# A change to a kernel

A Trainium2 kernel in Tile for eight cores. Each change is traced through the code before it is run; then its result is given, and at the end why.

## The inputs

From the reference program:

~~~python
kernel_name = 'mk_macaron_d1_jaxref_r8_b2c473'
_drawn_inputs = setup_float32
def setup_float32(seed: int=0):
    np.random.seed(seed)
    _w = jnp.asarray
    def _L0_attn_setup():
        import jax, jax.numpy as jnp
        import numpy as np
        HIDDEN = 512
        HEAD_DIM = 128
        N_Q_HEADS = 32
        N_KV_HEADS = 8
        SLIDING_WINDOW = 128
        ROPE_THETA = 10000.0
        BATCH, SEQ = (1, 256)
        def _rope(t, pos):
            d = t.shape[-1]
            half = d // 2
            inv_freq = ROPE_THETA ** (-jnp.arange(half, dtype=jnp.float32) / half)
            ang = pos[:, None].astype(jnp.float32) * inv_freq[None, :]
            cos = jnp.cos(ang)[None, :, None, :]
            sin = jnp.sin(ang)[None, :, None, :]
            t1, t2 = (t[..., :half], t[..., half:])
            return jnp.concatenate([t1 * cos - t2 * sin, t1 * sin + t2 * cos], axis=-1)
        key = jax.random.key(0)
        ks = jax.random.split(key, 5)
        w_scale = HIDDEN ** (-0.5)
        return {'x': jax.random.normal(ks[0], (BATCH, SEQ, HIDDEN), jnp.float32), 'wq': jax.random.normal(ks[1], (HIDDEN, N_Q_HEADS * HEAD_DIM), jnp.float32) * w_scale, 'wk': jax.random.normal(ks[2], (HIDDEN, N_KV_HEADS * HEAD_DIM), jnp.float32) * w_scale, 'wv': jax.random.normal(ks[3], (HIDDEN, N_KV_HEADS * HEAD_DIM), jnp.float32) * w_scale, 'wo': jax.random.normal(ks[4], (N_Q_HEADS * HEAD_DIM, HIDDEN), jnp.float32) * w_scale}
    _L0_attn_in = _L0_attn_setup()
    def _L0_ffn_setup():
        import jax, jax.numpy as jnp
        import numpy as np
        B, S, D, O, E, R = (2, 512, 512, 512, 8, 16)
        TOP_K = 2
        SCALING = 32.0 / 16.0
        key = jax.random.key(0)
        k = jax.random.split(key, 6)
        x = jax.random.normal(k[0], (B, S, D), dtype=jnp.float32)
        W_base = jax.random.normal(k[1], (O, D), dtype=jnp.float32) * 0.02
        b_base = jax.random.normal(k[2], (O,), dtype=jnp.float32) * 0.02
        W_router = jax.random.normal(k[3], (E, D), dtype=jnp.float32) * 0.01
        lora_A = jax.random.normal(k[4], (E, R, D), dtype=jnp.float32) * (1.0 / np.sqrt(D))
        lora_B = jax.random.normal(k[5], (E, O, R), dtype=jnp.float32) * 0.02
        return {'x': x, 'W_base': W_base, 'b_base': b_base, 'W_router': W_router, 'lora_A': lora_A, 'lora_B': lora_B}
    _L0_ffn_in = _L0_ffn_setup()
    _d = {'L0_attn_x': _L0_attn_in['x'], 'L0_attn_wq': _L0_attn_in['wq'], 'L0_attn_wk': _L0_attn_in['wk'], 'L0_attn_wv': _L0_attn_in['wv'], 'L0_attn_wo': _L0_attn_in['wo'], 'L0_ffn_W_base': _L0_ffn_in['W_base'], 'L0_ffn_b_base': _L0_ffn_in['b_base'], 'L0_ffn_W_router': _L0_ffn_in['W_router'], 'L0_ffn_lora_A': _L0_ffn_in['lora_A'], 'L0_ffn_lora_B': _L0_ffn_in['lora_B']}
    _x0 = _d['L0_attn_x']
    _d['L0_attn_x'] = jax.random.normal(jax.random.fold_in(jax.random.key(0), 1), (4, 256, 512), dtype=_x0.dtype)
    del _x0
    return _d
def setup_float32(seed=0):
    import zlib
    import numpy as np
    out = dict(_drawn_inputs(seed))
    spreads = {}
    factors = {}
    for name, (base, spread) in spreads.items():
        noise = np.random.default_rng([zlib.crc32(name.encode()), seed]).standard_normal(out[name].shape)
        drawn = base * np.exp(spread * noise) if base else spread * noise
        out[name] = jnp.asarray(drawn.astype(out[name].dtype))
    for name, factor in factors.items():
        out[name] = (out[name] * factor).astype(out[name].dtype)
    return out
def setup_inputs():
    return {k: jnp.asarray(v).astype(jnp.bfloat16) for k, v in setup_float32(0).items()}
~~~

## The kernel

This version passes the check below.

~~~python
import numpy as np
from concourse import bass, mybir
from concourse.masks import make_identity
from concourse.libnrt import (
    PhysicalAddress,
    get_dma_mask_from_physical,
    logical_to_physical_core_id,
)
F32 = mybir.dt.float32
BF16 = mybir.dt.bfloat16
U32 = mybir.dt.uint32
U16 = mybir.dt.uint16
ALU = mybir.AluOpType
ACTF = mybir.ActivationFunctionType
AX = mybir.AxisListType
POOL = mybir.EngineType.Pool
D = 512
NH = 16
NG = 4
EPS = 1e-5
NEG = -1.0e30
def input_shard_spec():
    b = ("core_a", "core_b")
    return {
        "L0_attn_x": (b, None, None),
        "L0_attn_wq": (None, "hbm"),
        "L0_attn_wk": (None, "hbm"),
        "L0_attn_wv": (None, "hbm"),
        "L0_attn_wo": ("hbm", None),
    }
def _bf16(a):
    import ml_dtypes
    return np.ascontiguousarray(a).astype(ml_dtypes.bfloat16)
def _tables():
    half = 64
    inv = 10000.0 ** (-np.arange(half, dtype=np.float64) / half)
    ang = np.arange(256, dtype=np.float64)[None, :] * inv[:, None]
    cos = np.concatenate([np.cos(ang), np.cos(ang)], 0)
    sin = np.concatenate([np.sin(ang), -np.sin(ang)], 0)
    sm = 128 ** -0.5
    i = np.arange(128)
    low = i[None, :] <= i[:, None]
    rope = np.concatenate([cos, sin, cos * sm, sin * sm], 1)
    masks = np.concatenate([np.ones((128, 128)), low.T.astype(np.float64), np.where(low, 0.0, NEG)], 1)
    return _bf16(np.concatenate([rope, masks], 1)), (~low).astype(np.uint16)
def _phys(arm, rank):
    base = arm.logical - arm.logical % 8
    return logical_to_physical_core_id(base + rank, arm.node_id_4, trn_type="TRN2")
def _route(arm, src, dst):
    ps, pd = _phys(arm, src), _phys(arm, dst)
    return PhysicalAddress.from_phys(pd), get_dma_mask_from_physical(ps, pd)
def kernel(tc, ins, outs):
    from contextlib import ExitStack
    nc = tc.nc
    x_d = ins["L0_attn_x"]
    wq_d, wk_d, wv_d, wo_d = (ins["L0_attn_" + n] for n in ("wq", "wk", "wv", "wo"))
    wb_d, bb_d, wr_d = ins["L0_ffn_W_base"], ins["L0_ffn_b_base"], ins["L0_ffn_W_router"]
    la_d, lb_d = ins["L0_ffn_lora_A"], ins["L0_ffn_lora_B"]
    out = outs[0]
    tabs, mask_u = _tables()
    tab_t = nc.inline_tensor(tabs, name="rope_and_masks")
    msk_t = nc.inline_tensor(mask_u, name="prev_mask")
    with ExitStack() as st:
        sb = st.enter_context(tc.sbuf_pool(name="sb", bufs=1))
        wk_ = st.enter_context(tc.sbuf_pool(name="work", bufs=2))
        ps = st.enter_context(tc.psum_pool(name="ps", bufs=1))
        def work(shape, dt, tag, bufs=None):
            kw = {} if bufs is None else {"bufs": bufs}
            return wk_.tile(shape, dt, tag=tag, name=tag, **kw)
        def psum(shape, tag, dt=F32):
            return ps.tile(shape, dt, tag=tag, name=tag, bufs={"q": 2, "s": 2, "t": 1, "o": 1, "y": 1, "f": 1}[tag])
        fin = [sb.tile([128, 3, n], BF16, name=f"fin{i}") for i, n in enumerate((D, D // 2, D // 2))]
        rcv = [sb.tile([128, D], BF16, name=f"rcv{t}") for t in range(2)]
        idn = sb.tile([128, 128], BF16, name="idn")
        hot = sb.tile([128, 256], BF16, name="hot")
        nc.vector.memset(hot[:], 0.5)
        make_identity(nc, idn[:])
        for f in fin:
            nc.vector.memset(f[:], 0.0)
        cc = st.enter_context(
            tc.collective(
                replica_groups=[list(range(8))],
                shared_outs=[fin[0][:], fin[1][:], fin[2][:], rcv[0][:], rcv[1][:]],
                sems=5,
            )
        )
        x_sb = sb.tile([128, 2, D], BF16, name="x_sb")
        wb_sb = sb.tile([128, 4, D], BF16, name="wb_sb")
        la_sb = sb.tile([128, D], BF16, name="la_sb")
        wr_sb = sb.tile([8, D], BF16, name="wr_sb")
        bb_bc = sb.tile([128, D], BF16, name="bb_bc")
        lb_sb = sb.tile([128, 4, 8, 16], BF16, name="lb_sb")
        ctab = sb.tile([128, 4 * 256 + 3 * 128], BF16, name="ctab")
        msk = sb.tile([128, 128], U16, name="msk")
        wk_sb = sb.tile([128, 4, D], BF16, name="wk_sb")
        wv_sb = sb.tile([128, 4, D], BF16, name="wv_sb")
        wq_sb = sb.tile([128, 4, 2048], BF16, name="wq_sb")
        wo_sb = sb.tile([128, NH, D], BF16, name="wo_sb")
        def load_wq(q):
            nc.sync.dma_start(
                out=wq_sb[:, :, q * 512 : (q + 1) * 512],
                in_=wq_d[:, q * 512 : (q + 1) * 512].rearrange("(k p) n -> p k n", p=128),
            )
        def load_wo(q):
            nc.sync.dma_start(
                out=wo_sb[:, q * 4 : (q + 1) * 4, :],
                in_=wo_d[q * 512 : (q + 1) * 512, :].rearrange("(h p) n -> p h n", p=128),
            )
        nc.sync.dma_start(out=x_sb[:, 0, :], in_=x_d[0, 0:128, :])
        nc.sync.dma_start(out=la_sb[:], in_=la_d[:, :, :].rearrange("e r d -> (e r) d"))
        nc.sync.dma_start(out=wb_sb[:], in_=wb_d[:, :].rearrange("(c p) d -> p c d", p=128))
        nc.sync.dma_start(out=bb_bc[:], in_=bb_d[:].rearrange("(a o) -> a o", a=1).to_broadcast([128, D]))
        nc.sync.dma_start(out=x_sb[:, 1, :], in_=x_d[0, 128:256, :])
        for c in range(4):
            nc.sync.dma_start(out=lb_sb[:, c], in_=lb_d[:, c * 128 : (c + 1) * 128, :].rearrange("e p r -> p e r"))
        nc.sync.dma_start(out=wk_sb[:], in_=wk_d[:, :].rearrange("(k p) n -> p k n", p=128))
        nc.sync.dma_start(out=ctab[:], in_=tab_t[:, :])
        load_wq(0)
        nc.sync.dma_start(out=wv_sb[:], in_=wv_d[:, :].rearrange("(k p) n -> p k n", p=128))
        load_wq(1)
        load_wq(2)
        load_wo(0)
        nc.sync.dma_start(out=msk[:], in_=msk_t[:, :])
        load_wq(3)
        load_wo(1)
        load_wo(2)
        load_wo(3)
        def bcast(a, n):
            return a.rearrange("p (o s) -> p o s", o=1).to_broadcast([128, n, a.shape[-1]])
        def rope_tab(j, t):
            return ctab[:, j * 256 + t * 128 : j * 256 + (t + 1) * 128]
        ONELOW, ADDM = ctab[:, 1024:1280], ctab[:, 1280:1408]
        IDN = idn[:]
        nc.gpsimd.dma_start(out=wr_sb[:], in_=wr_d[:, :])
        nc.scalar.preload_act_table_set("natural_log_exp_and_others")
        iota = sb.tile([128, 8], F32, name="iota")
        nc.gpsimd.iota(iota[:], [[1, 8]], base=0, channel_multiplier=0, allow_small_or_imprecise_dtypes=True)
        cb = sb.tile([128, 2], F32, name="cb")
        nc.vector.memset(cb[:, 0:1], EPS)
        nc.vector.memset(cb[:, 1:2], 1.0)
        wbT = sb.tile([128, 4, D], BF16, name="wbT")
        aT = sb.tile([128, 4, 136], BF16, name="aT")
        bT = sb.tile([128, D], BF16, name="bT")
        bh = sb.tile([128, D], F32, name="bh")
        def keep_warm(n, cols=256, bank="y"):
            pt = psum([128, 512], bank)
            for _ in range(n):
                nc.tensor.matmul(pt[:, 0:cols], hot[:, 0:128], hot[:, 0:cols], start=True, stop=True)
        def stats(src, tag):
            mv = moments(src, tag)
            return mv, rstd(mv, tag)
        def moments(src, tag):
            s6 = work([128, 6], F32, "s6" + tag)
            mv = work([128, 2], F32, "mv" + tag)
            nc.vector.bn_stats(s6[:], src)
            nc.vector.bn_aggr(mv[:], s6[:])
            return mv
        def rstd(mv, tag):
            rs = work([128, 1], F32, "rs" + tag)
            nc.scalar.activation(rs[:], mv[:, 1:2], ACTF.Ln, bias=cb[:, 0:1])
            nc.scalar.activation(rs[:], rs[:], ACTF.Exp, scale=-0.5)
            return rs
        def transpose_z(z, dst, banks, first=0):
            n = 4 // len(banks)
            for b, tag in enumerate(banks):
                pt = psum([128, n, 128], tag, BF16)
                for k in range(n):
                    c = (b * n + k) * 128
                    nc.tensor.transpose(pt[:, k, :], z[:, c : c + 128], IDN)
                (nc.vector.tensor_copy if b != first else nc.scalar.copy)(dst[:, b * n : (b + 1) * n], pt[:])
        class Ffn:
            def __init__(self, xin, xbias, xout, tag, banks):
                self.xin, self.xbias, self.xout, self.tag = xin, xbias, xout, tag
                self.bz, self.bh, self.bt, self.bb = banks
            def stat(self):
                self.moments()
                self.rstd()
            def moments(self):
                self.mv = moments(self.xin, self.tag)
            def rstd(self):
                self.rs = rstd(self.mv, self.tag)
            def center(self):
                self.z = work([128, D], BF16, "z", bufs=3)
                nc.vector.tensor_scalar(self.z[:], self.xin, self.mv[:, 0:1], None, ALU.subtract)
            def norm(self, first=0):
                self.zT = work([128, 4, 128], BF16, "zT")
                transpose_z(self.z, self.zT[:], self.bz, first)
            def route(self):
                self.ph = ph = psum([128, 136], self.bh)
                for k in range(4):
                    nc.tensor.matmul(ph[:], self.zT[:, k, :], aT[:, k, :], start=k == 0, stop=k == 3)
            def top2(self):
                ph = self.ph
                lg = work([128, 8], F32, "lg")
                mx = work([128, 8], F32, "mx")
                mi = work([128, 8], U32, "mi")
                mf = work([128, 2], F32, "mf")
                dl = work([128, 1], F32, "dl")
                w1 = work([128, 1], F32, "w1")
                e2 = work([128, 8], F32, "e2")
                df = work([128, 8], F32, "df")
                we = work([128, 8], F32, "we")
                nc.vector.tensor_copy(lg[:], ph[:, 128:136])
                nc.vector.max(mx[:], lg[:])
                nc.vector.tensor_sub(dl[:], mx[:, 1:2], mx[:, 0:1])
                self.r = lg, mx, mi, mf, w1, e2, df, we
                self.dl = dl
            def soft(self):
                w1 = self.r[4]
                nc.scalar.activation(w1[:], self.dl[:], ACTF.Exp, scale=self.rs[:])
                nc.scalar.activation(w1[:], w1[:], ACTF.Ln, bias=cb[:, 1:2])
                nc.scalar.activation(w1[:], w1[:], ACTF.Exp, scale=-1.0)
            def gate(self, between=None):
                lg, mx, mi, mf, w1, e2, df, we = self.r
                nc.vector.max_index(mi[:], mx[:], lg[:])
                if between:
                    between()
                nc.vector.tensor_copy(mf[:], mi[:, 0:2])
                nc.vector.tensor_scalar(e2[:], iota[:], mf[:, 1:2], None, ALU.is_equal)
                nc.vector.scalar_tensor_tensor(df[:], iota[:], mf[:, 0:1], e2[:], ALU.is_equal, ALU.subtract)
            def weigh(self):
                ph = self.ph
                lg, mx, mi, mf, w1, e2, df, we = self.r
                nc.vector.scalar_tensor_tensor(we[:], df[:], w1[:], e2[:], ALU.mult, ALU.add)
                self.hw = hw = work([128, 8, 16], BF16, "hw")
                nc.vector.tensor_mul(
                    hw[:],
                    ph[:, 0:128].rearrange("p (e r) -> p e r", e=8),
                    we[:].rearrange("p (e o) -> p e o", o=1).to_broadcast([128, 8, 16]),
                )
            def base(self, ks=range(4)):
                if 0 in ks:
                    self.pb = psum([128, D], self.bb)
                for k in ks:
                    nc.tensor.matmul(self.pb[:], self.zT[:, k, :], wbT[:, k, :], start=k == 0, stop=False)
            def lora(self):
                self.lora_turn()
                self.lora_copy()
            def lora_turn(self):
                self.pt = psum([128, 128], self.bt, BF16)
                nc.tensor.transpose(self.pt[:], self.hw[:].rearrange("p e r -> p (e r)"), IDN)
            def lora_copy(self):
                self.hT = work([128, 128], BF16, "hT")
                nc.scalar.copy(self.hT[:], self.pt[:])
            def base_half(self, i):
                pb = psum([128, 256], "q")
                for k in range(4):
                    nc.tensor.matmul(pb[:], self.zT[:, k, :], wbT[:, k, i * 256 : i * 256 + 256], start=k == 0, stop=False)
                return pb
            def finish_half(self, i, pb):
                cols = slice(i * 256, i * 256 + 256)
                nc.tensor.matmul(pb[:], self.hT[:], bT[:, cols], start=False, stop=True)
                nc.vector.scalar_tensor_tensor(x3h[i][:], pb[:], self.rs[:], self.xbias[:, cols], ALU.mult, ALU.add)
            def finish(self):
                nc.tensor.matmul(self.pb[:], self.hT[:], bT[:], start=False, stop=True)
                nc.vector.scalar_tensor_tensor(self.xout, self.pb[:], self.rs[:], self.xbias, ALU.mult, ALU.add)
        x1 = [sb.tile([128, D], F32, name=f"x1_{t}") for t in range(2)]
        x2 = [sb.tile([128, D], F32, name=f"x2_{t}") for t in range(2)]
        x3 = [sb.tile([128, D], BF16, name="x3_0"), None]
        xb = [sb.tile([128, D], F32, name=f"xb_{t}") for t in range(2)]
        xc = [sb.tile([128, D], F32, name=f"xc_{t}") for t in range(2)]
        z2T = [sb.tile([128, 4, 128], BF16, name=f"z2T_{t}") for t in range(2)]
        kr = [sb.tile([128, NG, 128], BF16, name=f"kr_{t}") for t in range(2)]
        v0 = sb.tile([128, D], BF16, name="v0")
        dv = sb.tile([128, D], BF16, name="dv")
        n2 = {}
        mv2 = {}
        def stat2(t):
            mv2[t] = moments(x1[t][:], "n")
        def rstd2(t):
            n2[t] = mv2[t], rstd(mv2[t], "n")
        z2 = {}
        def center2(t):
            mv, rs = n2[t]
            z2[t] = work([128, D], BF16, "z", bufs=3)
            nc.vector.tensor_scalar(z2[t][:], x1[t][:], mv[:, 0:1], rs[:], ALU.subtract, ALU.mult)
        def norm2(t, banks):
            transpose_z(z2[t], z2T[t][:], banks)
        class Rope:
            def __init__(self, t, dst, tab):
                self.cos, self.sin = bcast(rope_tab(tab, t), 4), bcast(rope_tab(tab + 1, t), 4)
                self.dst = dst
            def evac(self, pq):
                self.qb = work([128, 4, 128], BF16, "qb", bufs=3)
                nc.scalar.copy(self.qb[:], pq[:])
            def low(self, eng):
                self.rb = work([128, 4, 128], BF16, "rb", bufs=3)
                eng.tensor_mul(self.rb[0:64], self.qb[64:128], self.sin[64:128])
            def high(self, eng):
                eng.tensor_mul(self.rb[64:128], self.qb[0:64], self.sin[0:64])
            def cosine(self):
                self.ra = work([128, 4, 128], BF16, "ra", bufs=3)
                nc.vector.tensor_mul(self.ra[:], self.qb[:], self.cos)
            def add(self):
                nc.vector.tensor_add(self.dst, self.ra[:], self.rb[:])
        def project(pq, w, c0, t, heads):
            for hh in heads:
                c = c0 + hh * 128
                for k in range(4):
                    nc.tensor.matmul(pq[:, hh, :], w[:, k, c : c + 128], z2T[t][:, k, :], start=k == 0, stop=k == 3)
        rk = [Rope(t, kr[t][:], 2) for t in range(2)]
        def K(t, bank):
            pk = psum([128, 4, 128], bank)
            project(pk, wk_sb, 0, t, range(4))
            rk[t].evac(pk)
        def V(t, bank):
            pv = psum([128, D], bank)
            for k in range(4):
                nc.tensor.matmul(pv[:], z2T[t][:, k, :], wv_sb[:, k, :], start=k == 0, stop=k == 3)
            if t == 0:
                nc.scalar.copy(v0[:], pv[:])
            else:
                nc.vector.tensor_sub(dv[:], pv[:], v0[:])
        qr, pq, rq, pn, pT, oT, sc, nm, pe, ls = {}, {}, {}, {}, {}, {}, {}, {}, {}, {}
        def Q(u, half):
            t, g = divmod(u, 4)
            if half == 0:
                pq[u] = psum([128, 4, 128], "q")
            project(pq[u], wq_sb, g * 512, t, range(half * 2, half * 2 + 2))
            if half == 1:
                qr[u] = work([128, 4, 128], BF16, "qr", bufs=4)
                rq[u] = Rope(t, qr[u][:], 0)
                rq[u].evac(pq[u])
        def S(j):
            t, pr = divmod(j, 8)
            g = pr // 2
            q = qr[j // 2]
            hs = (pr % 2) * 2
            if t == 0:
                s = psum([128, 2, 128], "s")
                nc.tensor.matmul(s[:], IDN, bcast(ADDM, 2), start=True, stop=False, skip_group_check=True)
                for hh in range(2):
                    nc.tensor.matmul(s[:, hh, :], q[:, hs + hh, :], kr[0][:, g, :], start=False, stop=True, skip_group_check=True)
                sc[j] = s[:]
            else:
                s = psum([128, 2, 256], "s")
                for hh in range(2):
                    for b in range(2):
                        nc.tensor.matmul(s[:, hh, b * 128 : (b + 1) * 128], q[:, hs + hh, :], kr[b][:, g, :], start=True, stop=True)
                sc[j] = s[:, :, 128:256]
                sc[j, 0] = s[:, :, 0:128]
        def M(j):
            if j >= 8:
                nc.vector.copy_predicated(sc[j], bcast(msk[:], 2), sc[j, 0])
            nm[j] = work([128, 2], F32, "nm", bufs=4)
            nc.vector.tensor_reduce(nm[j][:], sc[j], AX.X, ALU.max, negate=True)
        def E(j):
            pe[j] = work([128, 2, 128], BF16, "p", bufs=4)
            ls[j] = work([128, 2], F32, "l", bufs=4)
            for hh in range(2):
                nc.scalar.activation(
                    pe[j][:, hh, :], sc[j][:, hh, :], ACTF.Exp, bias=nm[j][:, hh : hh + 1], accum_out=ls[j][:, hh : hh + 1]
                )
        def N(j):
            if j >= 16:
                return
            ri = work([128, 2], F32, "ri", bufs=4)
            nc.vector.reciprocal(ri[:], ls[j][:])
            pn[j] = work([128, 2, 128], BF16, "pn", bufs=4)
            nc.gpsimd.tensor_mul(pn[j][:], pe[j][:], ri[:].rearrange("p (a o) -> p a o", o=1).to_broadcast([128, 2, 128]))
        def T(j):
            t = j // 8
            pt = psum([128, 2, 128], "t", BF16)
            for hh in range(2):
                nc.tensor.transpose(pt[:, hh, :], pn[j][:, hh, :], IDN)
            pT[j] = work([128, t + 1, 2, 128], BF16, f"pT{t}", bufs=3)
            if t == 0:
                nc.vector.tensor_copy(pT[j][:, 0], pt[:])
            else:
                nc.vector.tensor_mul(
                    pT[j][:],
                    pt[:].rearrange("p (o h) s -> p o h s", o=1).to_broadcast([128, 2, 2, 128]),
                    ONELOW.rearrange("p (k o s) -> p k o s", k=2, o=1).to_broadcast([128, 2, 2, 128]),
                )
        po = {}
        def PV(j):
            t, pr = divmod(j, 8)
            g = pr // 2
            po[j] = psum([128, 2, 128], "o")
            nc.tensor.matmul(po[j][:], v0[:, g * 128 : (g + 1) * 128], pT[j][:, 0], start=True, stop=t == 0)
            if t:
                nc.tensor.matmul(po[j][:], dv[:, g * 128 : (g + 1) * 128], pT[j][:, 1], start=False, stop=True)
        def O(j):
            oT[j] = work([128, 2, 128], BF16, "oT", bufs=3)
            nc.scalar.copy(oT[j][:], po[j][:])
        y = {}
        def W(j):
            t, pr = divmod(j, 8)
            if pr == 0:
                y[t] = psum([128, D], "y")
            for hh in range(2):
                h = pr * 2 + hh
                nc.tensor.matmul(y[t][:], oT[j][:, hh, :], wo_sb[:, h, :], start=h == 0, stop=h == NH - 1)
        y_sb = [sb.tile([128, D], BF16, name=f"y_sb{t}") for t in range(2)]
        xy = [sb.tile([128, D], F32, name=f"xy{t}") for t in range(2)]
        exch_inc = {}
        def send(t):
            nc.scalar.copy(y_sb[t][:], y[t][:])
            for arm in tc.SwitchCoreId([POOL]):
                rank = arm.logical % 8
                pa, mask = _route(arm, rank, rank ^ 1)
                cc.remote_dma(
                    rcv[t][:], y_sb[t][:], remote_sem=cc.sems[t],
                    pid=pa.pnc, routing_id=pa.rid, dma_engine_mask=mask,
                )
            exch_inc[t] = bin(mask).count("1")
        def keep(t):
            (nc.vector if t else nc.gpsimd).tensor_add(xy[t][:], x1[t][:], y_sb[t][:])
        def receive(t):
            cc.wait_inc(cc.sems[t], exch_inc[t], acquire=[rcv[t][:]])
            if t == 0:
                nc.gpsimd.tensor_add(x2[t][:], xy[t][:], rcv[t][:])
                return
            f = f2[1]
            sm = work([128, 1], F32, "sm")
            nm = work([128, 1], F32, "nmean")
            va = work([128, 1], F32, "va")
            sq = work([128, D], BF16, "sq")
            f.rs = work([128, 1], F32, "rs_last")
            f.z = work([128, D], BF16, "z", bufs=3)
            nc.vector.scalar_tensor_tensor(x2[t][:], rcv[t][:], 1.0, xy[t][:], ALU.mult, ALU.add, accum_out=sm[:])
            nc.vector.tensor_scalar(nm[:], sm[:], -1.0 / D, None, ALU.mult)
            nc.vector.tensor_scalar(f.z[:], x2[t][:], nm[:], None, ALU.add)
            nc.scalar.activation(sq[:], x2[t][:], ACTF.Square, bias=nm[:], accum_out=va[:])
            nc.scalar.activation(f.rs[:], va[:], ACTF.Ln, bias=cb[:, 0:1], scale=1.0 / D)
            nc.scalar.activation(f.rs[:], f.rs[:], ACTF.Exp, scale=-0.5)
        def bias(t):
            nc.gpsimd.tensor_add(xc[t][:], x2[t][:], bh[:])
        x3h = [sb.tile([128, 256], BF16, name=f"x3h{i}") for i in range(2)]
        cuts = [
            (x3[0], slice(0, 128), slice(0, D)),
            (x3h[0], slice(128, 256), slice(0, 256)),
            (x3h[1], slice(128, 256), slice(256, 512)),
        ]
        def give(i):
            src, rows, cols = cuts[i]
            for arm in tc.SwitchCoreId([POOL]):
                rank = arm.logical % 8
                if rank >= 2:
                    pa, mask = _route(arm, rank, 0)
                    half = slice(rank % 2 * 64, rank % 2 * 64 + 64)
                    cc.remote_dma(
                        fin[i][half, rank // 2 - 1, :], src[half, :], remote_sem=cc.sems[2 + i],
                        pid=pa.pnc, routing_id=pa.rid, dma_engine_mask=mask,
                    )
            nc.scalar.dma_start(out=out[0, rows, cols], in_=src[:])
        def take(i):
            src, rows, cols = cuts[i]
            for arm in tc.SwitchCoreId([POOL]):
                rank = arm.logical % 8
                if rank == 0:
                    total = sum(bin(_route(arm, r, 0)[1]).count("1") for r in range(2, 8))
                    cc.wait_inc(cc.sems[2 + i], total, acquire=[fin[i][:]])
            nc.sync.dma_start(out=out[1:4, rows, cols].rearrange("b p d -> p b d"), in_=fin[i][:])
        st.enter_context(tc.manual_schedule())
        pool, dve = nc.gpsimd, nc.vector
        f1 = [
            Ffn(x_sb[:, 0, :], xb[0][:], x1[0][:], "a0", ("t", "f", "t", "q")),
            Ffn(x_sb[:, 1, :], xb[1][:], x1[1][:], "a1", ("o", "f", "o", "y")),
        ]
        f2 = [
            Ffn(x2[0][:], xc[0][:], x3[0][:], "c0", ("f", "f", "f", "q")),
            Ffn(x2[1][:], xc[1][:], None, "c1", ("st", "f", "o", "q")),
        ]
        def wb_turn(k, copy):
            pw = psum([128, 4, 128], "s", BF16)
            for c in range(4):
                nc.tensor.transpose(pw[:, c, :], wb_sb[:, c, k * 128 : (k + 1) * 128], IDN)
            src = pw[:].rearrange("p a b -> p (a b)")
            if copy == "dve":
                nc.vector.tensor_scalar(wbT[:, k, :], src, 0.5, None, ALU.mult)
            else:
                nc.scalar.mul(wbT[:, k, :], src, 0.5)
        keep_warm(11)
        f1[0].stat()
        f1[0].center()
        pt = psum([128, 4, 136], "f", BF16)
        for k in range(4):
            nc.tensor.transpose(pt[:, k, 0:128], la_sb[:, k * 128 : (k + 1) * 128], IDN)
        for k in range(4):
            nc.tensor.transpose(pt[:, k, 128:136], wr_sb[:, k * 128 : (k + 1) * 128], IDN[0:8, 0:8])
        nc.scalar.copy(aT[:], pt[:])
        keep_warm(3, 128)
        f1[0].norm(first=1)
        wb_turn(0, "act")
        wb_turn(1, "dve")
        f1[0].route()
        f1[0].top2()
        f1[0].soft()
        f1[0].gate(lambda: wb_turn(2, "dve"))
        wb_turn(3, "act")
        f1[0].base(range(3))
        f1[0].weigh()
        pool.tensor_scalar(bh[:], bb_bc[:], 0.5, None, ALU.mult)
        pool.tensor_add(xb[0][:], x_sb[:, 0, :], bh[:])
        pool.tensor_add(xb[1][:], x_sb[:, 1, :], bh[:])
        pt = psum([128, 4, 128], "o", BF16)
        for c in range(4):
            nc.tensor.transpose(pt[:, c, :], lb_sb[:, c].rearrange("p e r -> p (e r)"), IDN)
        f1[0].base(range(3, 4))
        f1[0].lora_turn()
        nc.scalar.copy(bT[:], pt[:].rearrange("p a b -> p (a b)"))
        f1[0].lora_copy()
        f1[1].stat()
        f1[1].center()
        f1[0].finish()
        f1[1].norm()
        f1[1].route()
        f1[1].base()
        stat2(0)
        rstd2(0)
        f1[1].top2()
        center2(0)
        norm2(0, "ts")
        f1[1].gate()
        pk = psum([128, 4, 128], "s")
        project(pk, wk_sb, 0, 0, range(4))
        f1[1].soft()
        rk[0].evac(pk)
        table = {}
        def at(i, slot, *fs):
            table.setdefault((i, slot), []).extend(fs)
        def run(i, slot):
            for f in table.get((i, slot), ()):
                f()
        for u in range(8):
            hi = dve
            at(2 * u - 8, "q", lambda u=u: Q(u, 0))
            at(2 * u - 7, "q", lambda u=u: Q(u, 1))
            at(2 * u - 6, "rope", lambda u=u: rq[u].low(pool), lambda u=u, hi=hi: rq[u].high(hi), lambda u=u: rq[u].cosine())
            at(2 * u - 5 if u else -6, "rope", lambda u=u: rq[u].add())
        at(-8, "rope", lambda: rk[0].low(pool), lambda: rk[0].high(dve), lambda: rk[0].cosine(), lambda: f1[1].weigh())
        at(-8, "rope", lambda: rk[0].add())
        at(-5, "x", lambda: f1[1].lora(), lambda: f1[1].finish())
        at(-3, "y", lambda: V(0, "y"))
        at(-4, "x", lambda: stat2(1))
        at(-3, "x", lambda: rstd2(1), lambda: center2(1))
        at(-2, "x", lambda: norm2(1, "f"))
        at(-1, "x", lambda: K(1, "f"))
        at(1, "rope", lambda: rk[1].low(pool), lambda: rk[1].high(dve), lambda: rk[1].cosine())
        at(2, "rope", lambda: rk[1].add())
        at(5, "x", lambda: V(1, "f"))
        at(9, "x", lambda: keep(0))
        at(10, "x", lambda: receive(0))
        at(11, "x", lambda: bias(0), lambda: f2[0].moments())
        at(12, "y", lambda: f2[0].rstd(), lambda: f2[0].center())
        at(13, "y", lambda: f2[0].norm())
        at(14, "y", lambda: f2[0].route())
        at(15, "y", lambda: f2[0].top2(), lambda: f2[0].gate(), lambda: f2[0].soft(), lambda: f2[0].weigh())
        def on(f, j):
            if 0 <= j < 16:
                f(j)
        for i in range(-8, 17):
            on(O, i - 1)
            on(E, i + 3)
            on(N, i + 2)
            on(S, i + 4)
            on(M, i + 4)
            run(i, "q")
            run(i, "rope")
            on(T, i + 1)
            on(W, i - 1)
            run(i, "x")
            on(PV, i)
            run(i, "y")
            if i == 8:
                send(0)
        f2[0].base()
        send(1)
        f2[0].lora()
        keep(1)
        f2[0].finish()
        give(0)
        take(0)
        keep_warm(8, 256, "s")
        receive(1)
        bias(1)
        f2[1].norm()
        f2[1].route()
        f2[1].top2()
        f2[1].soft()
        f2[1].gate()
        pb = [f2[1].base_half(i) for i in range(2)]
        keep_warm(2, 256, "s")
        f2[1].weigh()
        f2[1].lora()
        for i in range(2):
            f2[1].finish_half(i, pb[i])
            give(1 + i)
        take(1)
        take(2)
~~~

## The check

Each version is built for the chip and then run in the instruction-level simulator with its race detector on. The run must end, and the outputs must be finite and agree with the reference within bounds. A version can fail by a data race, a semaphore race, a deadlock, NaN or inf, wrong values, a read of memory that it has not written, or a refusal by the build. The simulator fills memory that was never written with NaN and refuses most reads of bytes that still belong to an earlier tile. Tile gives a tile its slot at its first write; tiles of one tag take their slots in the order in which the code first writes them, while other ready work may be reordered; a deadlock over slots is found when the kernel is built.

## Change 1, to the kernel above

~~~diff
--- before.py
+++ after.py
@@ -171,7 +171,7 @@
         class Ffn:
             def __init__(self, xin, xbias, xout, tag, banks):
                 self.xin, self.xbias, self.xout, self.tag = xin, xbias, xout, tag
-                self.bz, self.bh, self.bt, self.bb = banks
+                self.bz, self.bh, self.bt, self.bw, self.bb = banks
             def stat(self):
                 self.moments()
                 self.rstd()
@@ -186,11 +186,17 @@
                 self.zT = work([128, 4, 128], BF16, "zT")
                 transpose_z(self.z, self.zT[:], self.bz, first)
             def route(self):
-                self.ph = ph = psum([128, 136], self.bh)
+                self.ph = psum([128, 8], self.bh)
                 for k in range(4):
-                    nc.tensor.matmul(ph[:], self.zT[:, k, :], aT[:, k, :], start=k == 0, stop=k == 3)
+                    nc.tensor.matmul(self.ph[:], self.zT[:, k, :], aT[:, k, 128:136], start=k == 0, stop=k == 3)
+                hp = psum([128, 128], self.bt)
+                for k in range(4):
+                    nc.tensor.matmul(hp[:], aT[:, k, 0:128], self.zT[:, k, :], start=k == 0, stop=k == 3)
+                self.hp = hp
+            def hidden(self):
+                self.hT = work([128, 128], BF16, "hT")
+                nc.scalar.copy(self.hT[:], self.hp[:])
             def top2(self):
-                ph = self.ph
                 lg = work([128, 8], F32, "lg")
                 mx = work([128, 8], F32, "mx")
                 mi = work([128, 8], U32, "mi")
@@ -199,8 +205,8 @@
                 w1 = work([128, 1], F32, "w1")
                 e2 = work([128, 8], F32, "e2")
                 df = work([128, 8], F32, "df")
-                we = work([128, 8], F32, "we")
-                nc.vector.tensor_copy(lg[:], ph[:, 128:136])
+                we = work([128, 8], BF16, "we")
+                nc.vector.tensor_copy(lg[:], self.ph[:])
                 nc.vector.max(mx[:], lg[:])
                 nc.vector.tensor_sub(dl[:], mx[:, 1:2], mx[:, 0:1])
                 self.r = lg, mx, mi, mf, w1, e2, df, we
@@ -219,29 +225,19 @@
                 nc.vector.tensor_scalar(e2[:], iota[:], mf[:, 1:2], None, ALU.is_equal)
                 nc.vector.scalar_tensor_tensor(df[:], iota[:], mf[:, 0:1], e2[:], ALU.is_equal, ALU.subtract)
             def weigh(self):
-                ph = self.ph
                 lg, mx, mi, mf, w1, e2, df, we = self.r
                 nc.vector.scalar_tensor_tensor(we[:], df[:], w1[:], e2[:], ALU.mult, ALU.add)
-                self.hw = hw = work([128, 8, 16], BF16, "hw")
-                nc.vector.tensor_mul(
-                    hw[:],
-                    ph[:, 0:128].rearrange("p (e r) -> p e r", e=8),
-                    we[:].rearrange("p (e o) -> p e o", o=1).to_broadcast([128, 8, 16]),
-                )
+            def lora(self):
+                wx = psum([128, 128], self.bw)
+                we = self.r[7][:].rearrange("p (e o) -> p e o", o=1).to_broadcast([128, 8, 16])
+                nc.tensor.matmul(wx[:], we, IDN, start=True, stop=True)
+                self.hw = work([128, 128], BF16, "hw")
+                nc.vector.tensor_mul(self.hw[:], self.hT[:], wx[:])
             def base(self, ks=range(4)):
                 if 0 in ks:
                     self.pb = psum([128, D], self.bb)
                 for k in ks:
                     nc.tensor.matmul(self.pb[:], self.zT[:, k, :], wbT[:, k, :], start=k == 0, stop=False)
-            def lora(self):
-                self.lora_turn()
-                self.lora_copy()
-            def lora_turn(self):
-                self.pt = psum([128, 128], self.bt, BF16)
-                nc.tensor.transpose(self.pt[:], self.hw[:].rearrange("p e r -> p (e r)"), IDN)
-            def lora_copy(self):
-                self.hT = work([128, 128], BF16, "hT")
-                nc.scalar.copy(self.hT[:], self.pt[:])
             def base_half(self, i):
                 pb = psum([128, 256], "q")
                 for k in range(4):
@@ -249,10 +245,10 @@
                 return pb
             def finish_half(self, i, pb):
                 cols = slice(i * 256, i * 256 + 256)
-                nc.tensor.matmul(pb[:], self.hT[:], bT[:, cols], start=False, stop=True)
+                nc.tensor.matmul(pb[:], self.hw[:], bT[:, cols], start=False, stop=True)
                 nc.vector.scalar_tensor_tensor(x3h[i][:], pb[:], self.rs[:], self.xbias[:, cols], ALU.mult, ALU.add)
             def finish(self):
-                nc.tensor.matmul(self.pb[:], self.hT[:], bT[:], start=False, stop=True)
+                nc.tensor.matmul(self.pb[:], self.hw[:], bT[:], start=False, stop=True)
                 nc.vector.scalar_tensor_tensor(self.xout, self.pb[:], self.rs[:], self.xbias, ALU.mult, ALU.add)
         x1 = [sb.tile([128, D], F32, name=f"x1_{t}") for t in range(2)]
         x2 = [sb.tile([128, D], F32, name=f"x2_{t}") for t in range(2)]
@@ -339,9 +335,10 @@
                         nc.tensor.matmul(s[:, hh, b * 128 : (b + 1) * 128], q[:, hs + hh, :], kr[b][:, g, :], start=True, stop=True)
                 sc[j] = s[:, :, 128:256]
                 sc[j, 0] = s[:, :, 0:128]
-        def M(j):
+        def M0(j):
             if j >= 8:
                 nc.vector.copy_predicated(sc[j], bcast(msk[:], 2), sc[j, 0])
+        def M1(j):
             nm[j] = work([128, 2], F32, "nm", bufs=4)
             nc.vector.tensor_reduce(nm[j][:], sc[j], AX.X, ALU.max, negate=True)
         def E(j):
@@ -360,7 +357,7 @@
             nc.gpsimd.tensor_mul(pn[j][:], pe[j][:], ri[:].rearrange("p (a o) -> p a o", o=1).to_broadcast([128, 2, 128]))
         def T(j):
             t = j // 8
-            pt = psum([128, 2, 128], "t", BF16)
+            pt = psum([128, 2, 128], "q" if j > 9 and j % 2 else "t", BF16)
             for hh in range(2):
                 nc.tensor.transpose(pt[:, hh, :], pn[j][:, hh, :], IDN)
             pT[j] = work([128, t + 1, 2, 128], BF16, f"pT{t}", bufs=3)
@@ -422,8 +419,12 @@
             nc.vector.tensor_scalar(nm[:], sm[:], -1.0 / D, None, ALU.mult)
             nc.vector.tensor_scalar(f.z[:], x2[t][:], nm[:], None, ALU.add)
             nc.scalar.activation(sq[:], x2[t][:], ACTF.Square, bias=nm[:], accum_out=va[:])
-            nc.scalar.activation(f.rs[:], va[:], ACTF.Ln, bias=cb[:, 0:1], scale=1.0 / D)
-            nc.scalar.activation(f.rs[:], f.rs[:], ACTF.Exp, scale=-0.5)
+            last["va"] = va
+        last = {}
+        def last_rstd():
+            rs = f2[1].rs
+            nc.scalar.activation(rs[:], last["va"][:], ACTF.Ln, bias=cb[:, 0:1], scale=1.0 / D)
+            nc.scalar.activation(rs[:], rs[:], ACTF.Exp, scale=-0.5)
         def bias(t):
             nc.gpsimd.tensor_add(xc[t][:], x2[t][:], bh[:])
         x3h = [sb.tile([128, 256], BF16, name=f"x3h{i}") for i in range(2)]
@@ -455,12 +456,12 @@
         st.enter_context(tc.manual_schedule())
         pool, dve = nc.gpsimd, nc.vector
         f1 = [
-            Ffn(x_sb[:, 0, :], xb[0][:], x1[0][:], "a0", ("t", "f", "t", "q")),
-            Ffn(x_sb[:, 1, :], xb[1][:], x1[1][:], "a1", ("o", "f", "o", "y")),
+            Ffn(x_sb[:, 0, :], xb[0][:], x1[0][:], "a0", ("t", "f", "y", "t", "q")),
+            Ffn(x_sb[:, 1, :], xb[1][:], x1[1][:], "a1", ("o", "f", "t", "o", "y")),
         ]
         f2 = [
-            Ffn(x2[0][:], xc[0][:], x3[0][:], "c0", ("f", "f", "f", "q")),
-            Ffn(x2[1][:], xc[1][:], None, "c1", ("st", "f", "o", "q")),
+            Ffn(x2[0][:], xc[0][:], x3[0][:], "c0", ("f", "f", "q", "f", "q")),
+            Ffn(x2[1][:], xc[1][:], None, "c1", ("st", "f", "o", "y", "q")),
         ]
         def wb_turn(k, copy):
             pw = psum([128, 4, 128], "s", BF16)
@@ -485,6 +486,7 @@
         wb_turn(0, "act")
         wb_turn(1, "dve")
         f1[0].route()
+        f1[0].hidden()
         f1[0].top2()
         f1[0].soft()
         f1[0].gate(lambda: wb_turn(2, "dve"))
@@ -498,14 +500,14 @@
         for c in range(4):
             nc.tensor.transpose(pt[:, c, :], lb_sb[:, c].rearrange("p e r -> p (e r)"), IDN)
         f1[0].base(range(3, 4))
-        f1[0].lora_turn()
         nc.scalar.copy(bT[:], pt[:].rearrange("p a b -> p (a b)"))
-        f1[0].lora_copy()
+        f1[0].lora()
         f1[1].stat()
         f1[1].center()
         f1[0].finish()
         f1[1].norm()
         f1[1].route()
+        f1[1].hidden()
         f1[1].base()
         stat2(0)
         rstd2(0)
@@ -544,8 +546,8 @@
         at(10, "x", lambda: receive(0))
         at(11, "x", lambda: bias(0), lambda: f2[0].moments())
         at(12, "y", lambda: f2[0].rstd(), lambda: f2[0].center())
-        at(13, "y", lambda: f2[0].norm())
-        at(14, "y", lambda: f2[0].route())
+        at(13, "y", lambda: f2[0].norm(first=1))
+        at(14, "y", lambda: f2[0].route(), lambda: f2[0].hidden())
         at(15, "y", lambda: f2[0].top2(), lambda: f2[0].gate(), lambda: f2[0].soft(), lambda: f2[0].weigh())
         def on(f, j):
             if 0 <= j < 16:
@@ -555,10 +557,16 @@
             on(E, i + 3)
             on(N, i + 2)
             on(S, i + 4)
-            on(M, i + 4)
             run(i, "q")
-            run(i, "rope")
-            on(T, i + 1)
+            on(M0, i + 4)
+            if i < 4:
+                on(M1, i + 4)
+                run(i, "rope")
+                on(T, i + 1)
+            else:
+                on(T, i + 1)
+                on(M1, i + 4)
+                run(i, "rope")
             on(W, i - 1)
             run(i, "x")
             on(PV, i)
@@ -569,14 +577,15 @@
         send(1)
         f2[0].lora()
         keep(1)
-        f2[0].finish()
-        give(0)
-        take(0)
         keep_warm(8, 256, "s")
         receive(1)
         bias(1)
         f2[1].norm()
+        last_rstd()
+        f2[0].finish()
+        give(0)
         f2[1].route()
+        f2[1].hidden()
         f2[1].top2()
         f2[1].soft()
         f2[1].gate()
@@ -584,6 +593,7 @@
         keep_warm(2, 256, "s")
         f2[1].weigh()
         f2[1].lora()
+        take(0)
         for i in range(2):
             f2[1].finish_half(i, pb[i])
             give(1 + i)
~~~

### Trace

1. The hunks in order.
 - Ffn takes five bank tags (adds `bw`).
 - `route` splits into `ph` [128,8] and `hp` [128,128]; new `hidden` copies `hp` to `hT`.
 - `top2` reads `self.ph[:]`, and `we` becomes BF16.
 - `weigh` loses the product. `lora` spreads `we` by a matmul into `wx` (tag `bw`) and multiplies into `hw` [128,128]. `lora_turn` and `lora_copy` go.
 - `finish` and `finish_half` use `hw` as stationary operand.
 - `M` becomes `M0` and `M1`.
 - `T` takes tag "q" for odd j above 9.
 - `receive(1)` keeps `va` in `last`; `last_rstd` does Ln and Exp later.
 - Bank tuples change, and calls to `hidden` are added.
 - The loop body is reordered: T before M1 and rope when i >= 4.
 - The tail moves `f2[0].finish`, `give(0)` and `take(0)`.

2. Is the transposed LoRA path the same arithmetic? `nc.tensor.matmul(hp[:], aT[:, k, 0:128], self.zT[:, k, :], ...)` computes lhsT.T @ rhs, by the Trainium skill's TensorE page. `aT` is [d, er] and `zT` is [d, token], so `hp` is [er, token]. `wx` = we.T @ IDN: column m = e*16+r of the broadcast stationary operand holds `we[:, e]`, so wx[m, n] = we[n, e]. Then `hw` = hT * wx is [er, token], the layout that the transposed tile had. `bT` is [er, o], so `matmul(pb, hw, bT)` contracts over er. `rs` still multiplies in `finish`. The values agree; the extra BF16 rounding of `we` and `hT` is about 2^-9 relative on a LoRA term, and the router columns 128:136 keep their arithmetic.

3. Are the new operands legal? `we` is BF16 [128,8] viewed as [128,8,16] with a last step of 0, so 128 stationary columns, and IDN is BF16 too. Dim 0 carries the partitions, and later dims are element steps, as SBUF operands require. A step of 0 lies within the FWL step range that the TensorE page gives. The moving operand `bcast(ADDM, 2)` is already of this kind, but that is not proof for the stationary side; the Trainium skill states no prohibition and describes general step/count pairs for an operand. This remains a small residue. `tensor_mul(self.hw[:], self.hT[:], wx[:])` has one PSUM input, within VectorE's limit, and writes SBUF. `hp` is copied by ScalarE, which reads PSUM. Outputs of `hp` and `wx` are 512 bytes per partition, inside a bank.

4. Could the setup phase hold a one-slot PSUM tag too long?
 - f1[0]: `ph` in "f" follows the `aT` copy of the earlier "f" tile, and is last read by `top2`. `hp` in "y" follows `keep_warm(3, 128)` and is read by `hidden` at once. `wx` in "t" follows the norm's copy from "t".
 - f1[1]: norm takes "o" after the `bT` copy. `hp` takes "t" after f1[0]'s `wx` was read in `f1[0].lora()`. `hidden` reads it before `norm2(0, "ts")` writes "t".
 - `f1[1].base()` takes "y" after f1[0]'s `hp` was read, and holds it until `finish` at (-5,"x"); `V(0, "y")` comes at -3. `wx` in "o" at -5 follows norm's tile and precedes PV(0) at i=0.
 Each first write stands after the last read of the tile it displaces, so no cycle arises.

5. Does `T` in "q" collide with Q? Q(7) first writes at i=6 and is evacuated at i=7 by `rq[u].evac(pq[u])`. T(11), T(13) and T(15) run at i=10, 12 and 14, and each is read in the same call. At i=14 "y", f2[0]'s `hp` is written and copied by `hidden`. After the loop `f2[0].base()` takes a "q" slot; it is read by `f2[0].finish()`, which stands before the two `base_half` tiles. With two slots, the second base_half needs only that `pb` released. Closed by the order `f2[0].finish()` ... `pb = [...]`.

6. Do "f", "o" and "y" work for f2? On "f": V(1) at 5, norm at 13, `ph` at 14 read by `top2` at 15, `wx` after the loop read in `lora`, then f2[1]'s `ph`. On "o": PV(15) at i=15, read by O(15) at i=16, then f2[1]'s `hp`, copied by `hidden`. On "y": y[1] ends with W(15) at i=16, is copied in `send(1)`, then f2[1]'s `wx`. For f2[1].norm, "s" follows keep_warm and "t" follows T(14) at i=13. Nothing is left live.

7. Does the M split lose an order? At i, E takes j=i+3, whose M1 ran at i-1. S(i+4) at i needs slot of S(i+2), whose E was at i-1. M0(j) precedes M1(j) on VectorE within the iteration in both branches. First trip i=-8: j=-4 is skipped by `on`. Middle, i=4: S(8), M0(8), T(5), M1(8), then rope of u=5. Last j=15 comes at i=11, with E(15) at i=12. Rope moves later only within its iteration: u=7 adds at i=9, and S(14) is at i=10. N(j) one iteration earlier still feeds T(j). Tile orders the accesses to SBUF and PSUM that the code makes.

8. Is `rs` ready where read? `f.rs` is created in `receive(1)` and first written by `last_rstd()`, before `f2[1].soft()` and `finish_half`. `last["va"]` is set by the `Square` activation's `accum_out` before that. `last = {}` runs before any call to `receive`. `work` rings: `z` has three slots, and f2[1]'s `z` replaces z2[0], long done. `hT` and `hw` have two slots: f2[0]'s `hw` is still live until `finish`, while f2[1]'s takes the slot of f1[1]. `we` likewise: f2[0]'s is read in `lora` before f2[1]'s is written. `zT` of f2[0] is last read by `base`.

9. Can the moved exchange hang or race across cores? `send(1)` stands before `receive(1)` on every core, and nothing between needs another core's later step. `give(0)` now follows `receive(1)` and `f2[0].finish()`, so `x3[0]` is written before it is sent. `take(0)` waits on `cc.sems[2]`, which only `give(0)` of ranks 2 to 7 raises; the six senders reach it without waiting for rank 0's take, because each rank exchanges only with its partner, rank ^ 1, through `sems[0]` and `sems[1]`. `give(1)` uses sems[3], `give(2)` sems[4]. The sums of mask bits are unchanged. `fin[0]` is read by the DMA after `acquire=[fin[i][:]]`. No wait is removed.

10. Do PSUM groups clash? `ph`, `hp`, `wx` and `pb` are separate tiles in separate slots, and each group begins with `start`. The PSUM page's clearing of a whole bank therefore touches no open group. `finish` accumulates into `pb` with start=False after `base` set the bits, and `pb` owns its bank until then.

11. Weighing: no certain fault was found. The riskiest new access is the zero-step stationary view of `we`, whose shape, 8 by 16 against 128 output partitions, agrees and whose dtype matches IDN. The next is tag "q" in `T`, closed by `rq[u].evac(pq[u])` at i=7. The forecast is a pass, with a build refusal of the broadcast stationary operand as the main remainder.

Verdict before the run: it passes the check (chance of passing: 86 in 100).

### Result

The version was refused by the build.

~~~text
AssertionError: matmul: the stationary operand (lhsT) lowers to [[8, 128], [1, 8], [0, 16]], which must be a [K, M] pattern with exactly one free dimension (got 3 dims including the partition dim); slice or rearrange lhsT so its free dims merge (the compiler back end: "RHS AP can only have one free dimension")
~~~

## Trying a fix

The message refuses a matmul whose stationary operand lowers to [[8, 128], [1, 8], [0, 16]]. Those numbers fit only `we` in `lora`: rows of 8 elements on 128 partitions, then 8 experts at step 1 and 16 copies at step 0. The two free dims cannot merge, because step 1 is not 16 times step 0, and exactly one free dim is allowed. Step 3 left this operand as a residue instead of settling it. The line `nc.tensor.matmul(wx[:], we, IDN, start=True, stop=True)` set it off. The repair can supply the 16 copies as real, adjacent columns. `weigh` can write them on VectorE into a [128, 8, 16] tile, whose dims merge to 128 columns. The other new stationary operands, `aT[:, k, 0:128]` and `self.hw[:]`, already have one free dim.

~~~diff
--- before.py
+++ after.py
@@ -228,8 +228,9 @@
                 lg, mx, mi, mf, w1, e2, df, we = self.r
                 nc.vector.scalar_tensor_tensor(we[:], df[:], w1[:], e2[:], ALU.mult, ALU.add)
+                self.wide = work([128, 8, 16], BF16, "wide")
+                nc.vector.tensor_copy(self.wide[:], we[:].rearrange("p (e o) -> p e o", o=1).to_broadcast([128, 8, 16]))
             def lora(self):
                 wx = psum([128, 128], self.bw)
-                we = self.r[7][:].rearrange("p (e o) -> p e o", o=1).to_broadcast([128, 8, 16])
-                nc.tensor.matmul(wx[:], we, IDN, start=True, stop=True)
+                nc.tensor.matmul(wx[:], self.wide[:].rearrange("p e r -> p (e r)"), IDN, start=True, stop=True)
                 self.hw = work([128, 128], BF16, "hw")
                 nc.vector.tensor_mul(self.hw[:], self.hT[:], wx[:])
~~~

The stationary operand becomes 128 adjacent BF16 columns, and column e*16+r still holds the weight of expert e, so `wx` keeps its values. The new tag costs 512 bytes per partition over two slots, and each tile is read in its own `lora` before its slot returns. The copy follows its producer on VectorE. A second fault hidden by the early refusal, in the moved tail or the reused PSUM tags, is the main remaining risk, and it weighs little. Chance of passing: 87 in 100.

The patched version passed the check.

The run confirms that the build takes the [128, 8, 16] copy as stationary operand and that the moved steps and reused tags pass the check; the patched version was not run on a chip. The patch cures the fault for the check, since the 16 copies now lie in memory. It keeps the whole change and costs one more VectorE instruction in each call of `weigh` and 512 bytes per partition. The copy could also stand in `lora`.

## Why change 1 failed

The rule comes from the message: lhsT must lower to one free dimension. Two free dims merge only if the outer step equals the inner step times the inner count. Before the change, `lora_turn` transposed a product already written out as 128 columns, and the broadcast of `we` was an input of VectorE's `tensor_mul`, outside any stationary operand.

On a chip. The build refuses this version, so no program exists and nothing reaches a chip.

The trace in hindsight. Step 3 went wrong. It looked at the right operand and called it "128 stationary columns", counting elements rather than dims. It leaned on the FWL range, which is a condition for a faster weight load, and on "general step/count pairs for an operand", without testing whether 8 × 16 folds into one dim. `bcast(ADDM, 2)` is a moving operand and shows nothing for lhsT. Step 11 named this view the riskiest and still forecast a pass.

The printed code held a sign, though not a proof: in the passing kernel's matmul calls each stationary operand has one free dim, such as `self.zT[:, k, :]`, `q[:, hs + hh, :]` and `oT[j][:, hh, :]`. The broadcast views stand in moving operands or in inputs of other engines.

Step 5 holds: Q(7, 0) first writes at 2·7 − 8 = 6 and Q(7, 1) is evacuated at 2·7 − 7 = 7, both before T(11) at 10. Step 10 is too wide where it says "separate slots": for `f2[0]`, `ph` and `wx` both take the single slot of tag "f", one after the other. Its conclusion holds, because `top2` reads `ph` before `lora` writes `wx`.

To carry over. When a change makes a broadcast or rearranged view the stationary operand of a matmul, write out its step and count per dim and check that the free dims merge into one; an inner step of 0 under an outer step of 1 does not.
